# A change to a kernel

A Trainium2 kernel in raw Bass. Each change is traced through the code before it is run; then its result is given, and at the end why.

## The inputs

The reference program's inputs, by name, type and shape:

~~~text
x: float32 [1, 1024, 128]
ctx_1024: float32 [1, 6404, 128]
g_xattn: float32 [1]
g_ffn: float32 [1]
L0_xattn_Wq: float32 [128, 128]
L0_xattn_Wkv: float32 [16, 128]
L0_xattn_Wc: float32 [128, 128]
L0_ffn_rW1: float32 [128, 512]
L0_ffn_rb1: float32 [512]
L0_ffn_rW2: float32 [512, 512]
L0_ffn_rb2: float32 [512]
L0_ffn_rW3: float32 [512, 8]
L0_ffn_rb3: float32 [8]
L0_ffn_eW1: float32 [8, 128, 512]
L0_ffn_eb1: float32 [8, 512]
L0_ffn_eW2: float32 [8, 512, 128]
L0_ffn_eb2: float32 [8, 128]
~~~

## The kernel

This version passes the check below. Parts that the changes do not touch are left out, as marked.

~~~python
from contextlib import ExitStack
import concourse.bass as bass
from concourse import mybir
F32 = mybir.dt.float32
F32R = mybir.dt.float32r
BF16 = mybir.dt.bfloat16
U32 = mybir.dt.uint32
ALU = mybir.AluOpType
ACT = mybir.ActivationFunctionType
AX = mybir.AxisListType
P = 128
D = 128
TOK = 1024
NT = TOK // P
M = 6404
PAIRS = M // 2
NKV = -(-PAIRS // P)
TAIL = PAIRS - (NKV - 1) * P
H, DH = 16, 8
HALF = 512
NL = TOK // HALF
SCALE = 1.0 / (DH ** 0.5)
EPS = 1e-5
HID = 4 * D
KH = HID // P
E, TOPK = 8, 2
CAP = int(TOK / E * 1.25)
SLOTS = E * CAP
NS = SLOTS // P
NG, GH = 4, 4
RS = 32
W = 256
NQ = TOK // W
TQ = W // P
HB = HALF // W
NCH = 8
CH_ENDS = [2 * -(-PAIRS * (c + 1) // (2 * NCH)) for c in range(NCH)]
CHUNKS = [(0 if c == 0 else CH_ENDS[c - 1], CH_ENDS[c]) for c in range(NCH)]
CHUNK = max(e - b for b, e in CHUNKS)
MID = CHUNKS[NCH // 2][0]
NKG = -(-PAIRS // HALF)
LOWEST = -3.0e38
LEAD = 5
FAR = 16384.0
def program(nc, x, ctx_mem, g_xattn, g_ffn, Wq, Wkv, Wc, rW1, rb1, rW2, rb2, rW3, rb3, eW1, eb1, eW2, eb2, out):
    kv = ctx_mem.rearrange("a m d -> (a m) d")
    kv_pairs = ctx_mem.rearrange("a (r two) d -> (a r) (two d)", two=2)
    xf = x.rearrange("a l d -> (a l) d")
    outf = out.rearrange("a l d -> (a l) d")
    with ExitStack() as stack:
        def sb(name, shape, dt=F32):
            return stack.enter_context(nc.sbuf_tensor(name, shape, dt))
        def sem(name):
            return stack.enter_context(nc.semaphore(name))
        ps = stack.enter_context(nc.psum_tensor("ps", [P, 8 * HALF], F32))
        def bank(b, n=1):
            return ps[:, b * HALF:(b + n) * HALF]
        ident = sb("ident", [P, P])
# ... lines 59 to 61 left out
        consts = sb("consts", [P, HALF])
        C_WQ, C_WC, C_WKV, C_B, C_ROW = 0, 128, 256, 272, 320
        gates = sb("gates", [P, 2])
        xn = sb("xn", [P, NT, D])
        xnT = sb("xnT", [P, TOK])
# ... lines 67 to 83 left out
        def sba(name, shape, dt=F32):
            return attention.enter_context(nc.sbuf_tensor(name, shape, dt))
# ... lines 86 to 91 left out
        wc_nat = sba("wc_nat", [P, D])
        bias_nat = sba("bias_nat", [E * KH + 2 * KH + E, P])
        row10 = sba("row10", [1, E + 2])
        wq_rep = sba("wq_rep", [P, H, RS])
        wk_rep = sba("wk_rep", [P, GH, RS])
        kd_blk = sba("kd_blk", [P, GH, HALF], F32R)
        q_rows = sba("q_rows", [P, NG, TOK], F32R)
        with ExitStack() as early:
            gain = early.enter_context(nc.sbuf_tensor("gain", [P, 3, CHUNK], F32))
            q_nat = early.enter_context(nc.sbuf_tensor("q_nat", [P, NT, D], F32))
            q_a = early.enter_context(nc.sbuf_tensor("q_a", [P, HALF], F32R))
            pick_p = early.enter_context(nc.sbuf_tensor("pick_p", [P, NT, P], BF16))
            q_x = early.enter_context(nc.sbuf_tensor("q_x", [P, HALF], F32))
        k_blk = sba("k_blk", [P, GH, TOK], F32R)
        q_hi = sba("q_hi", [P, TOK], F32R)
        q_lo = sba("q_lo", [P, TOK], F32R)
        part_i = sba("part_i", [P, 1], mybir.dt.int32)
        best = sba("best", [P, 2, 2, 8])
        best8 = sba("best8", [P, 2, 2, 8])
        at8 = sba("at8", [P, 2, 2, 8], U32)
        later = sba("later", [P, 1])
        apart = sba("apart", [P, 1])
        at = sba("at", [P, 2], U32)
        pair = sba("pair", [P, 2, 2 * D])
        dot = sba("dot", [P, 2])
# ... lines 117 to 144 left out
        k_a = sba("k_a", [P, 2, P], F32R)
        rr = sba("rr", [P, 1])
        ge = sba("ge", [P, 8])
        q_low = sba("q_low", [P, 1])
        q_sgn = sba("q_sgn", [P, 1])
        k_low = sba("k_low", [P, 1])
        k_sgn = sba("k_sgn", [P, 1])
        k_one = sba("k_one", [P, 1])
        v_ext = sba("v_ext", [P, NT, RS])
        mx = sba("mx", [P, NT, H])
        nm_hi = shared[0:H, 0:TOK]
        nm_lo = shared[0:H, TOK:2 * TOK]
        kd_a = shared[:, 2 * TOK:2 * TOK + HALF]
        kv_flat = kv_nat[:].rearrange("p t two d -> p (t two d)")
        m_all = (kv_flat[:, 0:PAIRS], kv_flat[:, PAIRS:2 * PAIRS])
        probs = kv_flat[:, 0:8 * W].rearrange("p (a j l) -> p a j l", a=2, j=GH)
        av = kv_flat[:, 8 * W:16 * W].rearrange("p (a g l) -> p a g l", a=2, g=NG)
# ... lines 162 to 174 left out
        with ExitStack() as hidden:
            h1 = hidden.enter_context(nc.sbuf_tensor("h1", [P, KH, TOK], F32))
            h2 = hidden.enter_context(nc.sbuf_tensor("h2", [P, KH, TOK], F32))
# ... lines 178 to 224 left out
        s_const = sem("pool_consts");
# ... lines 226 to 229 left out
        s_kvT = sem("kv_transposed"); s_khi = sem("kvt_hi_ready"); s_klo = sem("kvt_lo_ready")
        s_sc = sem("scores_ready"); s_scd = sem("score_gains_product"); s_rl = sem("gains_ready"); s_qn = sem("q_nat_ready"); s_pair = [sem("pair0_gathered"), sem("pair1_gathered")]; s_kd = sem("pairs_differenced"); s_qnp = sem("q_nat_product"); s_dots = sem("pair_products_ready"); s_kz = sem("key_blocks_zeroed"); s_scu = sem("scores_used"); s_idx = sem("idx_ready")
        s_diag = sem("diag_ready"); s_row = sem("id_row_product"); s_rowc = sem("id_row_copied")
        s_q4 = sem("q_rows_product"); s_qa = sem("q_rows_rounded"); s_q4u = sem("q_rows_ready"); s_own = sem("own_row_ready"); s_at = sem("winning_pair_ready"); s_dot = sem("dot_ready"); s_hits = sem("hits_ready")
        s_first = sem("first_ready"); s_slot = sem("slots_product"); s_pk = sem("picks_ready")
        s_rows = sem("rows_product"); s_count = sem("row_count_ready"); s_idxc = sem("row_list_ready")
        s_mem = [sem(f"mem_gathered{j}") for j in range(4)]
# ... lines 237 to 243 left out
        s_dve = sem("dve_step"); s_dveb = sem("dve_attention_step"); s_pool = sem("pool_step")
# ... lines 245 to 256 left out
        KV_PIECE = 5
# ... lines 258 to 261 left out
        def turns(c):
            upto = [2 * -(-e // HALF) for _, e in CHUNKS] + [2 * NKG]
            return range(0 if c < 0 else upto[c], upto[c + 1])
        def max_jobs(T):
            units = H // (2 if T <= 4 else 1)
            jobs = []
            for i in range(NT):
                jobs += [(i, u) for u in range(units)]
                if i:
                    jobs.insert(len(jobs) - units + 1, (i - 1, None))
            return jobs + [(NT - 1, None)]
        def by_rise(T, m):
            return max_jobs(T)[m][1] is not None and m in jobs_at(T, -1)
        def place_of(T, m):
            return m % (4 if m in jobs_at(T, -1) else 2)
        def rises_before(T, m):
            return sum(by_rise(T, k) for k in range(m))
        def heads_of(T, unit):
            hu = 2 if T <= 4 else 1
            g, j = divmod(unit * hu, GH)
            return g, j, j + hu
        def max_turns(T):
            jobs = max_jobs(T)
            return [jobs.index((TQ * (q + 1) - 1, None)) + 1 for q in range(NQ)]
        def jobs_at(T, step):
            n, steps = len(max_jobs(T)), NQ * NG * T
            def upto(x):
                return min(n, max_turns(T)[0] + LEAD + -(-(x + 1) * n // steps))
            return range(0 if step < 0 else upto(step - 1), upto(step))
        HIDDEN_AT = {0: [(1, 0)], 1: [(1, 1), (1, 2)], 2: [(1, 3)], 4: [(2, 0)], 6: [(2, 1)], 8: [(2, 2)]}
        def by_count(eng, emit):
            with eng.register("rows_" + str(eng.engine).split(".")[-1]) as reg:
                eng.wait_ge(s_count, 1)
                eng.reg_load(reg, n_rows[0:1, 0:1])
                n = eng.snap(reg, min_val=1, max_val=TOK)
                with eng.If(n <= 3 * P):
                    emit(3)
                with eng.Else():
                    with eng.If(n <= 4 * P):
                        emit(4)
                    with eng.Else():
                        emit(NT)
        @block.sync
        def _(sp):
# ... lines 306 to 312 left out
            sp.dma_start(kv_nat[0:TAIL, NKV - 1].rearrange("p two d -> p (two d)"),
                         kv_pairs[(NKV - 1) * P:PAIRS, :]).then_inc(s_kv[5], 16)
            sp.dma_start(rw1_sb[:], rW1).then_inc(s_w, 16)
            sp.dma_start(rw2_sb[:], rW2.rearrange("(k p) n -> p k n", p=P)).then_inc(s_w, 16)
            sp.dma_start(rw3_sb[:], rW3.rearrange("(k p) n -> p k n", p=P)).then_inc(s_w, 16)
            sp.dma_start(ew1_sb[:], eW1.rearrange("e c h -> c e h")).then_inc(s_w, 16)
            sp.dma_start(ew2_sb[:], eW2.rearrange("e (k p) c -> p e k c", p=P)).then_inc(s_w, 16)
            def minus_max_rows(T):
                for q, done in enumerate(max_turns(T)):
                    sp.wait_ge(s_p1u, done)
                    cols = slice(q * W, (q + 1) * W)
                    for r, src in ((3 * DH, nm_hi), (3 * DH + 1, nm_lo)):
                        sp.dma_start(q_rows[r:P:RS, :, cols].bitcast(F32), src[:, cols].bitcast(F32)
                                     ).then_inc(s_nmrow[q], 16)
# ... lines 327 to 333 left out
        def _(pool):
            n = [0]
            def link(ins):
                n[0] += 1
                ins.then_inc(s_pool, 1)
                pool.wait_ge(s_pool, n[0])
# ... lines 340 to 363 left out
            link(pool.tensor_scalar(thr[:], iota1[:, 0:NS], float(P), -float(P), ALU.mult, ALU.add))
            link(pool.iota(part_i[:], pattern=[[0, 1]], base=0, channel_multiplier=1))
            link(pool.tensor_copy(rr[:], part_i[:]))
            for j in range(1, GH):
                link(pool.tensor_scalar(ge[:, j:j + 1], rr[:], float(RS), -float(RS), ALU.is_ge, ALU.mult))
                link(pool.tensor_tensor(rr[:], rr[:], ge[:, j:j + 1], ALU.add))
            for k, r in enumerate((DH, 2 * DH, 3 * DH, 3 * DH + 2)):
                link(pool.tensor_scalar(ge[:, 4 + k:5 + k], rr[:], float(r), None, ALU.is_ge))
            link(pool.tensor_tensor(q_low[:], ge[:, 4:5], ge[:, 5:6], ALU.subtract))
            link(pool.tensor_tensor(k_low[:], ge[:, 5:6], ge[:, 6:7], ALU.subtract))
            link(pool.tensor_tensor(k_one[:], ge[:, 6:7], ge[:, 7:8], ALU.subtract))
            link(pool.tensor_scalar(q_sgn[:], q_low[:], -2.0, 1.0, ALU.mult, ALU.add))
            link(pool.tensor_scalar(k_sgn[:], k_low[:], -2.0, 1.0, ALU.mult, ALU.add))
            link(pool.memset(wq_rep[:], 0.0))
            pool.memset(wk_rep[:], 0.0).then_inc(s_const, 1)
            link(pool.memset(all_b[:], 1.0))
            link(pool.tensor_copy(below_b[:], below[:]))
            link(pool.memset(first[:], 0.0))
            link(pool.memset(seen_f[:], 0.0))
            link(pool.memset(hits_a[:], 0.0))
            pool.memset(v_ext[:], 0.0)
            pool.memset(kd_blk[:].bitcast(F32), 0.0)
            def low_queries(k):
                g, half = k // NL, k % NL
                pool.wait_ge(s_qa, k + 1)
                pool.tensor_tensor(q_rows[:, g, half * HALF:(half + 1) * HALF], q_x[:], q_a[:].bitcast(F32), ALU.add
                                   ).then_inc(s_q4u, 1)
            def index_of(i):
                link(pool.tensor_copy(at_f[:], at[:, i % 2:i % 2 + 1]))
                pool.wait_ge(s_dot, i + 1)
                link(pool.tensor_scalar(odd[:], dot[:, i % 2:i % 2 + 1], 0.0, None, ALU.is_gt))
                link(pool.tensor_scalar(idxf[:, i:i + 1], at_f[:], 2.0, odd[:, 0:1], ALU.mult, ALU.add))
                if i:
                    pool.wait_ge(s_row, i)
                pool.tensor_scalar(diag[:], ident[:], idxf[:, i:i + 1], None, ALU.mult).then_inc(s_diag, 1)
            def own_row(i):
                pool.wait_ge(s_rowc, i + 1)
                if i:
                    pool.wait_ge(s_hits, i)
                pool.tensor_tensor(own[:], id_row[:, i * P:(i + 1) * P], not_earlier[:], ALU.add).then_inc(s_own, 1)
            def first_of(i):
                pool.wait_ge(s_hits, i + 1)
                link(pool.tensor_tensor(hits_a[:, i:i + 1], hits_a[:, i:i + 1], hits_b[:, i:i + 1], ALU.add))
                link(pool.tensor_scalar(first[:, i:i + 1], hits_a[:, i:i + 1], 0.0, None, ALU.is_equal))
                pool.tensor_tensor(seen_f[:, i + 1:i + 2], seen_f[:, i:i + 1], first[:, i:i + 1], ALU.add
                                   ).then_inc(s_first, 1)
                pool.wait_ge(s_first, i + 1)
            for i in range(NT):
                if i >= 1:
                    low_queries(i - 1)
                if i >= 2:
                    own_row(i - 2)
                if i >= 1:
                    index_of(i - 1)
                if i >= 2:
                    first_of(i - 2)
                if i == NT - 1:
                    own_row(i - 1)
                b2 = i % 2
                pool.wait_ge(s_at, i + 1)
                pool.indirect_dma_start(out=pair[:, b2, :], out_offset=None, in_=kv_pairs,
                                        in_offset=bass.IndirectOffsetOnAxis(ap=at[:, b2:b2 + 1], axis=0)
                                        ).then_inc(s_pair[b2], 16)
                if i == NT - 1:
                    low_queries(NT - 1)
                    break
                pool.wait_ge(s_pair[b2], 16 * (i // 2 + 1))
                link(pool.tensor_tensor(pair[:, b2, D:], pair[:, b2, D:], pair[:, b2, 0:D], ALU.subtract))
                pool.wait_ge(s_qn, i // 4 + 1)
                pool.tensor_tensor(pair[:, b2, 0:D], pair[:, b2, D:], q_nat[:, i, :], ALU.mult).then_inc(s_dots, 1)
            first_of(NT - 2)
            def gather(T):
                pool.wait_ge(s_idxc, 1)
                for t in range(T):
                    if t >= 4:
                        pool.wait_ge(s_mT, t - 3)
                    pool.indirect_dma_start(out=mem[:, t, :], out_offset=None, in_=kv,
                                            in_offset=bass.IndirectOffsetOnAxis(ap=row_u[:, t:t + 1], axis=0)
                                            ).then_inc(s_mem[t % 4], 16)
                    if t == 2:
                        pool.memset(k_blk[:].bitcast(F32)[:, :, 0:T * P], 0.0).then_inc(s_kz, 1)
# ... lines 445 to 467 left out
        def _(act):
# ... lines 469 to 480 left out
            def round_kv(jobs):
                for k in jobs:
                    g, part = divmod(k, 2)
                    act.wait_ge(s_kvT, k + 1)
                    cols = slice(g * HALF, min((g + 1) * HALF, PAIRS))
                    act.copy(kvt_hi[part][:, cols], ps[:, (6 + part) * HALF:(6 + part) * HALF + cols.stop - cols.start]
                             ).then_inc(s_khi, 1)
            def copy_turned(half):
                act.wait_ge(s_xT, half + 1)
                act.copy(xnT[:, half * HALF:(half + 1) * HALF], bank(q_bank[half])).then_inc(s_xTs, 1)
            def round_q(half):
                act.wait_ge(s_qp, half + 1)
                act.copy(q_hi[:, half * HALF:(half + 1) * HALF], bank(q_bank[half])).then_inc(s_qhi, 1)
            def copy_q_nat(half):
                act.wait_ge(s_qnp, half + 1)
                act.copy(q_nat[:, 4 * half:4 * half + 4, :], bank(6).rearrange("p (t e) -> p t e", t=4)).then_inc(s_qn, 1)
# ... lines 497 to 501 left out
            round_kv(turns(0))
            def index_row(i):
                act.wait_ge(s_row, i + 1)
                act.copy(id_row[:, i * P:(i + 1) * P], ps[:, 6 * HALF:6 * HALF + P]).then_inc(s_rowc, 1)
            def side_jobs(i):
                if i >= 2:
                    index_row(i - 2)
                act.wait_ge(s_q4, i)
                if i >= 2:
                    act.wait_ge(s_q4u, i - 1)
                act.activation(q_x[:], bank(7), ACT.Identity, scale=q_low[:, 0:1])
                act.activation(q_a[:], bank(7), ACT.Identity, scale=q_sgn[:, 0:1]).then_inc(s_qa, 1)
            for i in range(NT):
                for c, (start, end) in enumerate(CHUNKS):
                    if i == 0 and c:
# ... lines 517 to 522 left out
                    act.activation(gain[:, m % 3, 0:end - start], ps[:, b:b + end - start], ACT.Relu).then_inc(s_rl, 1)
                    if c == 2 and i >= 1:
                        side_jobs(i)
                    if i == 1 and c == 1:
                        copy_turned(1)
                    if i == 1 and c == 4:
                        round_q(1)
                    if i == 1 and c == 7:
                        copy_q_nat(1)
                if i == 0:
                    copy_q_nat(0)
                    act.wait_ge(s_cT, 2)
                    act.copy(consts[:, D:C_ROW + 10], ps[:, 7 * HALF + D:7 * HALF + C_ROW + 10]).then_inc(s_cs, 1)
                    act.wait_ge(s_cs, 2)
                    act.activation(gates[:], consts[:, C_ROW + E:C_ROW + E + 2], ACT.Tanh).then_inc(s_cs, 1)
                    act.wait_ge(s_const, 4)
                    act.copy(wk_rep[:, :, 0:3 * DH].rearrange("p j (r d) -> p j r d", r=3),
                             consts[:, C_WKV:C_WKV + DH].unsqueeze(1).unsqueeze(1).broadcast_to([P, GH, 3, DH])
                             ).then_inc(s_cs, 1)
                    act.copy(wq_rep[:, :, 0:3 * DH].rearrange("p h (r d) -> p h r d", r=3),
                             consts[:, C_WQ:C_WQ + D].rearrange("p (h d) -> p h d", h=H).unsqueeze(2)
                             .broadcast_to([P, H, 3, DH])).then_inc(s_cs, 1)
            side_jobs(NT)
            index_row(NT - 1)
            def hidden_rows(layer, half, k):
                src, done, to, c = ((s_h1, s_h1s, h1, C_B + E * KH) if layer == 1 else
                                    (s_h2, s_h2s, h2, C_B + E * KH + KH))
                n = KH * half + k
                act.wait_ge(src, n + 1)
                act.activation(to[:, k, half * HALF:(half + 1) * HALF], bank(n % 4), ACT.Relu,
                               bias=consts[:, c + k:c + k + 1]).then_inc(done, 1)
# ... lines 554 to 569 left out
                def rise_of(m):
                    if by_rise(T, m):
                        act.wait_ge(s_p1d, rises_before(T, m) + 1)
                        w = (2 if T <= 4 else 1) * T * P // 2
                        b = (2 * place_of(T, m) + 1) * HALF
                        act.activation(rise[:, place_of(T, m), 0:w], ps[:, b:b + w], ACT.Relu).then_inc(s_p1r, 1)
                for m in jobs_at(T, -1):
                    rise_of(m)
                def copy_av(group):
                    q, g = divmod(group, NG)
                    act.wait_ge(s_avd, (group + 1) * T)
                    if q >= 2:
                        act.wait_ge(s_avT, TQ * (q - 1))
                    act.copy(av[:, q % 2, g, :], ps[:, 6 * HALF:6 * HALF + W]).then_inc(s_avc, 1)
# ... lines 584 to 650 left out
        def _(dve):
            n = [0]
            def link(ins):
                n[0] += 1
                ins.then_inc(s_dve, 1)
                dve.wait_ge(s_dve, n[0])
            def normalise(src, tiles, phase):
                dve.wait_ge(s_rstd, phase)
                for i in tiles:
                    dve.tensor_scalar(xn[:, i, :], src[:, i, :], mv[:, i, 0:1], rstd[:, i:i + 1],
                                      ALU.subtract, ALU.mult).then_inc(s_xn, 1)
# ... lines 662 to 676 left out
            def kvt_lows(jobs):
                for k in jobs:
                    g, part = divmod(k, 2)
                    dve.wait_ge(s_khi, k + 1)
                    cols = slice(g * HALF, min((g + 1) * HALF, PAIRS))
                    dve.tensor_tensor(kvt_lo[part][:, cols], ps[:, (6 + part) * HALF:(6 + part) * HALF + cols.stop - cols.start],
                                      kvt_hi[part][:, cols], ALU.subtract).then_inc(s_klo, 1)
            def low_q(half):
                dve.wait_ge(s_qhi, half + 1)
                cols = slice(half * HALF, (half + 1) * HALF)
                dve.tensor_tensor(q_lo[:, cols], bank(q_bank[half]), q_hi[:, cols], ALU.subtract).then_inc(s_qlo, 1)
# ... lines 688 to 691 left out
            def dot_of(i):
                dve.wait_ge(s_dots, i + 1)
                dve.tensor_reduce(dot[:, i % 2:i % 2 + 1], pair[:, i % 2, 0:D], AX.X, ALU.add).then_inc(s_dot, 1)
            def hits_of(i):
                if i:
                    dve.wait_ge(s_diag, i + 1)
                    dve.wait_ge(s_rowc, i)
                    dve.wait_ge(s_hits, i)
                    dve.tensor_scalar(junk[:, P:P + i * P], id_row[:, 0:i * P], idxf[:, i:i + 1], 0.0, ALU.is_equal,
                                      ALU.add, accum_out=hits_a[:, i:i + 1])
                dve.wait_ge(s_own, i + 1)
                dve.tensor_scalar(junk[:, 0:P], own[:], idxf[:, i:i + 1], 0.0, ALU.is_equal, ALU.add,
                                  accum_out=hits_b[:, i:i + 1]).then_inc(s_hits, 1)
            kvt_lows(turns(0))
            for i in range(NT):
                b2 = i % 2
                for c, (start, end) in enumerate(CHUNKS):
                    if i == 0 and c:
                        kvt_lows(turns(c))
                    m = i * NCH + c
                    if c == 0 and i >= 2:
                        dve.wait_ge(s_idx, 2 * i - 2)
                    dve.wait_ge(s_sc, m + 1)
                    dve.wait_ge(s_rl, m + 1)
                    b = 2 * (m % 3) * HALF
                    dve.tensor_tensor_reduce(out=m_all[b2][:, start:end], in0=ps[:, b:b + end - start],
                                             in1=gain[:, m % 3, 0:end - start], scale=1.0, scalar=LOWEST,
                                             op0=ALU.add, op1=ALU.max, accum_out=best[:, b2, c // 4, c % 4:c % 4 + 1]).then_inc(s_scu, 1)
                    if c % 4 == 3:
                        half = slice(0, MID) if c == 3 else slice(MID, PAIRS)
                        if i >= 2 and c == 3:
                            dve.wait_ge(s_at, i - 1)
                        dve.wait_ge(s_scu, m + 1)
                        link(dve.max(best8[:, b2, c // 4, :], best[:, b2, c // 4, :]))
                        dve.max_index(at8[:, b2, c // 4, :], best8[:, b2, c // 4, :], m_all[b2][:, half]).then_inc(s_idx, 1)
                    if c == NCH - 1:
                        n[0] += 1
                        dve.tensor_tensor(later[:], best8[:, b2, 1, 0:1], best8[:, b2, 0, 0:1], ALU.is_gt).then_inc(s_dve, 1)
                        dve.wait_ge(s_idx, 2 * i + 2)
                        link(dve.scalar_tensor_tensor(out=apart[:], in0=at8[:, b2, 1, 0:1], scalar=float(MID),
                                                      in1=at8[:, b2, 0, 0:1], op0=ALU.add, op1=ALU.subtract))
                        dve.scalar_tensor_tensor(out=at[:, b2:b2 + 1], in0=apart[:], scalar=later[:, 0:1],
                                                 in1=at8[:, b2, 0, 0:1], op0=ALU.mult, op1=ALU.add).then_inc(s_at, 1)
                    if i == 1 and c == 4:
                        low_q(1)
                    if c == 5 and i >= 1:
                        dot_of(i - 1)
                    if c == 6 and i >= 2:
                        hits_of(i - 2)
            hits_of(NT - 2)
            i, b2 = NT - 1, (NT - 1) % 2
            dve.wait_ge(s_pair[b2], 16 * NT // 2)
            link(dve.tensor_tensor(pair[:, b2, D:], pair[:, b2, D:], pair[:, b2, 0:D], ALU.subtract))
            link(dve.tensor_tensor(pair[:, b2, 0:D], pair[:, b2, D:], q_nat[:, i, :], ALU.mult))
# ... lines 746 to 792 left out
                def link(ins):
                    n[0] += 1
                    ins.then_inc(s_dveb, 1)
                    dve.wait_ge(s_dveb, n[0])
# ... lines 797 to 998 left out
            def out_rows(c):
                t, b = slice(2 * c, 2 * c + 2), combine_at(2 * c)
                low = ps[:, b:b + HALF].rearrange("p (t k d) -> p t k d", t=2, k=2)[:, :, 1, :]
                dve.wait_ge(s_acc, c + 1)
                dve.tensor_tensor(fin[:, t, :], low, acc[:, t, :], ALU.add).then_inc(s_fin, 2)
# ... lines 1004 to 1012 left out
        def _(pe):
# ... lines 1014 to 1017 left out
            def turn_kv(jobs):
                for k in jobs:
                    g, part = divmod(k, 2)
                    if k >= 2:
                        pe.wait_ge(s_klo, k - 1)
                    for t in range(4 * g, min(4 * g + 4, NKV)):
                        pe.wait_ge(s_kd, t // KV_PIECE + 1)
                        r = P if t < NKV - 1 else TAIL
                        col = (6 + part) * HALF + (t - 4 * g) * P
                        last = pe.transpose(ps[:, col:col + r], kv_nat[0:r, t, part, :], ident[0:r, 0:r])
                    last.then_inc(s_kvT, 1)
            def turn_x(half):
                pe.wait_ge(s_xn, 4 * (half + 1))
                for t in range(4):
                    last = pe.transpose(ps[:, q_bank[half] * HALF + t * P:q_bank[half] * HALF + (t + 1) * P],
                                        xn[:, 4 * half + t, :], ident[:])
                last.then_inc(s_xT, 1)
            def project_q(half):
                pe.wait_ge(s_xTs, half + 1)
                pe.matmul(bank(q_bank[half]), consts[:, C_WQ:C_WQ + D], xnT[:, half * HALF:(half + 1) * HALF],
                          start=True, stop=True).then_inc(s_qp, 1)
            def project_q_nat(half):
                pe.wait_ge(s_qlo, half + 1)
                for t in range(4):
                    last = pe.matmul(ps[:, 6 * HALF + t * P:6 * HALF + (t + 1) * P],
                                     xnT[:, half * HALF + t * P:half * HALF + (t + 1) * P], consts[:, C_WQ:C_WQ + D],
                                     start=True, stop=True)
                last.then_inc(s_qnp, 1)
# ... lines 1046 to 1052 left out
            def small_operands():
                pe.wait_ge(s_const, 2)
                pe.wait_ge(s_small, 16 * 9)
                pe.wait_ge(s_klo, 2 * NKG)
                pe.transpose(ps[:, b7 + C_WC:b7 + C_WC + D], wc_nat[:], ident[:])
                pe.transpose(ps[:, b7 + C_WKV:b7 + C_WKV + 2 * DH], wkv_nat[:], ident[0:2 * DH, 0:2 * DH])
                nb = E * KH + 2 * KH + E
                pe.transpose(ps[:, b7 + C_B:b7 + C_B + nb], bias_nat[:], ident[0:nb, 0:nb])
                pe.matmul(ps[:, b7 + C_ROW:b7 + C_ROW + 10], ones[0:1, :], row10[:], start=True, stop=True
                          ).then_inc(s_cT, 1)
            def index_row(i):
                pe.wait_ge(s_diag, i + 1)
                if i:
                    pe.wait_ge(s_rowc, i)
                else:
                    pe.wait_ge(s_qn, NL)
                pe.matmul(ps[:, 6 * HALF:6 * HALF + P], ones[:], diag[:], start=True, stop=True).then_inc(s_row, 1)
            def side_jobs(i):
                if i >= 2:
                    index_row(i - 2)
                g, half = (i - 1) // NL, (i - 1) % NL
                pe.wait_ge(s_cs, 5)
                if i >= 2:
                    pe.wait_ge(s_qa, i - 1)
                pe.matmul(bank(7), wq_rep[:, GH * g:GH * (g + 1), :].rearrange("p j r -> p (j r)"),
                          xnT[:, half * HALF:(half + 1) * HALF], start=True, stop=True).then_inc(s_q4, 1)
            for i in range(NT):
                q_h, q_l = q_hi[:, i * P:(i + 1) * P], q_lo[:, i * P:(i + 1) * P]
                for c, (start, end) in enumerate(CHUNKS):
# ... lines 1082 to 1090 left out
                    for part, done in ((1, s_scd), (0, s_sc)):
# ... lines 1092 to 1095 left out
                        pe.matmul(o, q_h, lo, start=False, stop=False)
                        pe.matmul(o, q_l, hi, start=False, stop=True).then_inc(done, 1)
                    if c == 2 and i >= 1:
                        side_jobs(i)
                    if i == 1 and c == 0:
                        pe.wait_ge(s_qn, 1)
                        turn_x(1)
                    if i == 1 and c == 3:
# ... lines 1104 to 1108 left out
                    project_q_nat(0)
                    small_operands()
            side_jobs(NT)
            index_row(NT - 1)
            pe.wait_ge(s_first, NT)
            pe.wait_ge(s_rowc, NT)
            sl = ps[:, 6 * HALF + P:6 * HALF + P + NT + 1]
# ... lines 1116 to 1137 left out
            def turn_xn(half):
                pe.wait_ge(s_xn, NT + 4 * (half + 1))
                for t in range(4):
                    last = pe.transpose(ps[:, (4 + half) * HALF + t * P:(4 + half) * HALF + (t + 1) * P],
                                        xn[:, 4 * half + t, :], ident[:])
                last.then_inc(s_xT, 1)
            def attention_pe(T):
# ... lines 1145 to 1165 left out
                          ).then_inc(s_kdp, 1)
                pe.wait_ge(s_kb, T)
                pe.wait_ge(s_kdb, 1)
                pe.wait_ge(s_q4u, NT)
                jobs, steps, n = max_jobs(T), NG * T, 0
                hu = 2 if T <= 4 else 1
                def weigh(u):
                    group, t = divmod(u, T)
                    pe.wait_ge(s_ex, (GH // HB) * (u + 1))
                    if t == 0 and group:
                        pe.wait_ge(s_avc, group)
                    for j in range(GH):
                        last = pe.matmul(ps[RS * j:RS * (j + 1), 6 * HALF:6 * HALF + W], v_ext[:, t, :],
                                         probs[:, u % 2, j, :], start=(t == 0), stop=(t == T - 1),
                                         skip_group_check=True)
                    last.then_inc(s_avd, 1)
# ... lines 1182 to 1269 left out
            def router_products(tiles):
                for i in tiles:
                    pe.wait_ge(s_h2s, KH * (i // 4 + 1))
                    for c in range(KH):
                        o = (6 + i // 4) * HALF + (i % 4) * E
                        last = pe.matmul(ps[:, o:o + E], h2[:, c, i * P:(i + 1) * P],
                                         rw3_sb[:, c, :], start=(c == 0), stop=(c == KH - 1))
                    last.then_inc(s_r, 1)
# ... lines 1278 to 1355 left out
_INS = ['x', 'ctx_1024', 'g_xattn', 'g_ffn', 'L0_xattn_Wq', 'L0_xattn_Wkv', 'L0_xattn_Wc', 'L0_ffn_rW1', 'L0_ffn_rb1',
        'L0_ffn_rW2', 'L0_ffn_rb2', 'L0_ffn_rW3', 'L0_ffn_rb3', 'L0_ffn_eW1', 'L0_ffn_eb1', 'L0_ffn_eW2', 'L0_ffn_eb2']
def kernel(**inputs):
# ... lines 1359 to 1364 left out
    for name in _INS:
        a = _np.ascontiguousarray(inputs[name])
        arrays[f"in_{name}_dram"] = a
        args.append(nc.dram_tensor(f"in_{name}_dram", a.shape, _mybir.dt.from_np(a.dtype), kind="ExternalInput").ap())
    args.append(nc.dram_tensor("out_0_dram", (1, TOK, D), _mybir.dt.float32, kind="ExternalOutput").ap())
# ... lines 1370 to 1373 left out
~~~

## The check

Each version is built for the chip and then run in the instruction-level simulator with its race detector on. The run must end, and the outputs must be finite and agree with the reference within bounds. A version can fail by a data race, a semaphore race, a deadlock, NaN or inf, wrong values, a read of memory that it has not written, or a refusal by the build. The simulator fills memory that was never written with NaN and refuses most reads of bytes that still belong to an earlier tile.

## Change 1, to the kernel above

~~~diff
--- before.py
+++ after.py
@@ -40,6 +40,8 @@
 MID = CHUNKS[NCH // 2][0]
 NKG = -(-PAIRS // HALF)
 LOWEST = -3.0e38
+SEARCHED = NT - 2
+STEP = CHUNKS[1][1] - CHUNKS[1][0]
 LEAD = 5
 FAR = 16384.0
 def program(nc, x, ctx_mem, g_xattn, g_ffn, Wq, Wkv, Wc, rW1, rb1, rW2, rb2, rW3, rb3, eW1, eb1, eW2, eb2, out):
@@ -92,24 +94,26 @@
         wc_nat = sba("wc_nat", [P, D])
         bias_nat = sba("bias_nat", [E * KH + 2 * KH + E, P])
         row10 = sba("row10", [1, E + 2])
-        wq_rep = sba("wq_rep", [P, H, RS])
         wk_rep = sba("wk_rep", [P, GH, RS])
         kd_blk = sba("kd_blk", [P, GH, HALF], F32R)
         q_rows = sba("q_rows", [P, NG, TOK], F32R)
         with ExitStack() as early:
             gain = early.enter_context(nc.sbuf_tensor("gain", [P, 3, CHUNK], F32))
             q_nat = early.enter_context(nc.sbuf_tensor("q_nat", [P, NT, D], F32))
-            q_a = early.enter_context(nc.sbuf_tensor("q_a", [P, HALF], F32R))
+            sel_hi = early.enter_context(nc.sbuf_tensor("sel_hi", [P, H, RS], F32R))
+            sel_lo = early.enter_context(nc.sbuf_tensor("sel_lo", [P, H, RS], F32R))
             pick_p = early.enter_context(nc.sbuf_tensor("pick_p", [P, NT, P], BF16))
-            q_x = early.enter_context(nc.sbuf_tensor("q_x", [P, HALF], F32))
         k_blk = sba("k_blk", [P, GH, TOK], F32R)
         q_hi = sba("q_hi", [P, TOK], F32R)
         q_lo = sba("q_lo", [P, TOK], F32R)
         part_i = sba("part_i", [P, 1], mybir.dt.int32)
-        best = sba("best", [P, 2, 2, 8])
+        best = sba("best", [P, 2, 3, 8])
         best8 = sba("best8", [P, 2, 2, 8])
         at8 = sba("at8", [P, 2, 2, 8], U32)
         later = sba("later", [P, 1])
+        chunk8 = sba("chunk8", [P, 2, 8], U32)
+        chunk_row = sba("chunk_row", [P, 2], U32)
+        first_row = sba("first_row", [P, 1])
         apart = sba("apart", [P, 1])
         at = sba("at", [P, 2], U32)
         pair = sba("pair", [P, 2, 2 * D])
@@ -145,8 +149,6 @@
         k_a = sba("k_a", [P, 2, P], F32R)
         rr = sba("rr", [P, 1])
         ge = sba("ge", [P, 8])
-        q_low = sba("q_low", [P, 1])
-        q_sgn = sba("q_sgn", [P, 1])
         k_low = sba("k_low", [P, 1])
         k_sgn = sba("k_sgn", [P, 1])
         k_one = sba("k_one", [P, 1])
@@ -155,6 +157,8 @@
         nm_hi = shared[0:H, 0:TOK]
         nm_lo = shared[0:H, TOK:2 * TOK]
         kd_a = shared[:, 2 * TOK:2 * TOK + HALF]
+        chosen = kd_blk[:].bitcast(F32)[:, 0:2, 0:CHUNK]
+        m_rows = [nc.dram_tensor(f"m_rows{i}", [P * NCH, CHUNK], F32) for i in range(SEARCHED)]
         kv_flat = kv_nat[:].rearrange("p t two d -> p (t two d)")
         m_all = (kv_flat[:, 0:PAIRS], kv_flat[:, PAIRS:2 * PAIRS])
         probs = kv_flat[:, 0:8 * W].rearrange("p (a j l) -> p a j l", a=2, j=GH)
@@ -230,7 +234,7 @@
         s_kvT = sem("kv_transposed"); s_khi = sem("kvt_hi_ready"); s_klo = sem("kvt_lo_ready")
         s_sc = sem("scores_ready"); s_scd = sem("score_gains_product"); s_rl = sem("gains_ready"); s_qn = sem("q_nat_ready"); s_pair = [sem("pair0_gathered"), sem("pair1_gathered")]; s_kd = sem("pairs_differenced"); s_qnp = sem("q_nat_product"); s_dots = sem("pair_products_ready"); s_kz = sem("key_blocks_zeroed"); s_scu = sem("scores_used"); s_idx = sem("idx_ready")
         s_diag = sem("diag_ready"); s_row = sem("id_row_product"); s_rowc = sem("id_row_copied")
-        s_q4 = sem("q_rows_product"); s_qa = sem("q_rows_rounded"); s_q4u = sem("q_rows_ready"); s_own = sem("own_row_ready"); s_at = sem("winning_pair_ready"); s_dot = sem("dot_ready"); s_hits = sem("hits_ready")
+        s_q4 = sem("q_rows_product"); s_qa = sem("q_rows_ready"); s_cr = sem("best_chunk_ready"); s_mst = [sem(f"m_rows_stored{i}") for i in range(SEARCHED)]; s_ch = [sem("chunk0_gathered"), sem("chunk1_gathered")]; s_own = sem("own_row_ready"); s_at = sem("winning_pair_ready"); s_dot = sem("dot_ready"); s_hits = sem("hits_ready")
         s_first = sem("first_ready"); s_slot = sem("slots_product"); s_pk = sem("picks_ready")
         s_rows = sem("rows_product"); s_count = sem("row_count_ready"); s_idxc = sem("row_list_ready")
         s_mem = [sem(f"mem_gathered{j}") for j in range(4)]
@@ -317,6 +321,11 @@
             sp.dma_start(rw3_sb[:], rW3.rearrange("(k p) n -> p k n", p=P)).then_inc(s_w, 16)
             sp.dma_start(ew1_sb[:], eW1.rearrange("e c h -> c e h")).then_inc(s_w, 16)
             sp.dma_start(ew2_sb[:], eW2.rearrange("e (k p) c -> p e k c", p=P)).then_inc(s_w, 16)
+            for i in range(SEARCHED):
+                for c in range(NCH):
+                    sp.wait_ge(s_scu, i * NCH + c + 1)
+                    sp.dma_start(m_rows[i].rearrange("(p c) k -> p c k", c=NCH)[:, c, :],
+                                 m_all[i % 2][:, c * STEP:c * STEP + CHUNK]).then_inc(s_mst[i], 16)
             def minus_max_rows(T):
                 for q, done in enumerate(max_turns(T)):
                     sp.wait_ge(s_p1u, done)
@@ -364,17 +373,17 @@
             link(pool.tensor_scalar(thr[:], iota1[:, 0:NS], float(P), -float(P), ALU.mult, ALU.add))
             link(pool.iota(part_i[:], pattern=[[0, 1]], base=0, channel_multiplier=1))
             link(pool.tensor_copy(rr[:], part_i[:]))
+            pool.tensor_scalar(first_row[:], rr[:], float(NCH), None, ALU.mult).then_inc(s_const, 1)
             for j in range(1, GH):
                 link(pool.tensor_scalar(ge[:, j:j + 1], rr[:], float(RS), -float(RS), ALU.is_ge, ALU.mult))
                 link(pool.tensor_tensor(rr[:], rr[:], ge[:, j:j + 1], ALU.add))
             for k, r in enumerate((DH, 2 * DH, 3 * DH, 3 * DH + 2)):
                 link(pool.tensor_scalar(ge[:, 4 + k:5 + k], rr[:], float(r), None, ALU.is_ge))
-            link(pool.tensor_tensor(q_low[:], ge[:, 4:5], ge[:, 5:6], ALU.subtract))
             link(pool.tensor_tensor(k_low[:], ge[:, 5:6], ge[:, 6:7], ALU.subtract))
             link(pool.tensor_tensor(k_one[:], ge[:, 6:7], ge[:, 7:8], ALU.subtract))
-            link(pool.tensor_scalar(q_sgn[:], q_low[:], -2.0, 1.0, ALU.mult, ALU.add))
             link(pool.tensor_scalar(k_sgn[:], k_low[:], -2.0, 1.0, ALU.mult, ALU.add))
-            link(pool.memset(wq_rep[:], 0.0))
+            link(pool.memset(sel_hi[:].bitcast(F32), 0.0))
+            link(pool.memset(sel_lo[:].bitcast(F32), 0.0))
             pool.memset(wk_rep[:], 0.0).then_inc(s_const, 1)
             link(pool.memset(all_b[:], 1.0))
             link(pool.tensor_copy(below_b[:], below[:]))
@@ -382,12 +391,25 @@
             link(pool.memset(seen_f[:], 0.0))
             link(pool.memset(hits_a[:], 0.0))
             pool.memset(v_ext[:], 0.0)
-            pool.memset(kd_blk[:].bitcast(F32), 0.0)
-            def low_queries(k):
-                g, half = k // NL, k % NL
-                pool.wait_ge(s_qa, k + 1)
-                pool.tensor_tensor(q_rows[:, g, half * HALF:(half + 1) * HALF], q_x[:], q_a[:].bitcast(F32), ALU.add
-                                   ).then_inc(s_q4u, 1)
+            def gather_chunk(i):
+                b2 = i % 2
+                pool.wait_ge(s_cr, i + 1)
+                pool.wait_ge(s_mst[i], 16 * NCH)
+                pool.indirect_dma_start(out=chosen[:, b2, :], out_offset=None, in_=m_rows[i][:, :],
+                                        in_offset=bass.IndirectOffsetOnAxis(ap=chunk_row[:, b2:b2 + 1], axis=0)
+                                        ).then_inc(s_ch[b2], 16)
+            def gather_pair(i):
+                b2 = i % 2
+                pool.wait_ge(s_at, i + 1)
+                pool.indirect_dma_start(out=pair[:, b2, :], out_offset=None, in_=kv_pairs,
+                                        in_offset=bass.IndirectOffsetOnAxis(ap=at[:, b2:b2 + 1], axis=0)
+                                        ).then_inc(s_pair[b2], 16)
+            def products_of(i):
+                b2 = i % 2
+                pool.wait_ge(s_pair[b2], 16 * (i // 2 + 1))
+                link(pool.tensor_tensor(pair[:, b2, D:], pair[:, b2, D:], pair[:, b2, 0:D], ALU.subtract))
+                pool.wait_ge(s_qn, i // 4 + 1)
+                pool.tensor_tensor(pair[:, b2, 0:D], pair[:, b2, D:], q_nat[:, i, :], ALU.mult).then_inc(s_dots, 1)
             def index_of(i):
                 link(pool.tensor_copy(at_f[:], at[:, i % 2:i % 2 + 1]))
                 pool.wait_ge(s_dot, i + 1)
@@ -408,30 +430,28 @@
                 pool.tensor_tensor(seen_f[:, i + 1:i + 2], seen_f[:, i:i + 1], first[:, i:i + 1], ALU.add
                                    ).then_inc(s_first, 1)
                 pool.wait_ge(s_first, i + 1)
-            for i in range(NT):
-                if i >= 1:
-                    low_queries(i - 1)
+            for i in range(1, NT):
                 if i >= 2:
+                    products_of(i - 2)
+                if i - 1 < SEARCHED:
+                    gather_chunk(i - 1)
+                else:
+                    products_of(i - 1)
+                if i >= 2:
+                    index_of(i - 2)
                     own_row(i - 2)
-                if i >= 1:
+                if i - 1 < SEARCHED:
+                    gather_pair(i - 1)
+                else:
                     index_of(i - 1)
                 if i >= 2:
                     first_of(i - 2)
                 if i == NT - 1:
                     own_row(i - 1)
-                b2 = i % 2
-                pool.wait_ge(s_at, i + 1)
-                pool.indirect_dma_start(out=pair[:, b2, :], out_offset=None, in_=kv_pairs,
-                                        in_offset=bass.IndirectOffsetOnAxis(ap=at[:, b2:b2 + 1], axis=0)
-                                        ).then_inc(s_pair[b2], 16)
-                if i == NT - 1:
-                    low_queries(NT - 1)
-                    break
-                pool.wait_ge(s_pair[b2], 16 * (i // 2 + 1))
-                link(pool.tensor_tensor(pair[:, b2, D:], pair[:, b2, D:], pair[:, b2, 0:D], ALU.subtract))
-                pool.wait_ge(s_qn, i // 4 + 1)
-                pool.tensor_tensor(pair[:, b2, 0:D], pair[:, b2, D:], q_nat[:, i, :], ALU.mult).then_inc(s_dots, 1)
+                if i >= SEARCHED:
+                    gather_pair(i)
             first_of(NT - 2)
+            pool.memset(kd_blk[:].bitcast(F32), 0.0)
             def gather(T):
                 pool.wait_ge(s_idxc, 1)
                 for t in range(T):
@@ -504,13 +524,9 @@
                 act.wait_ge(s_row, i + 1)
                 act.copy(id_row[:, i * P:(i + 1) * P], ps[:, 6 * HALF:6 * HALF + P]).then_inc(s_rowc, 1)
             def side_jobs(i):
-                if i >= 2:
-                    index_row(i - 2)
+                g, half = (i - 1) // NL, (i - 1) % NL
                 act.wait_ge(s_q4, i)
-                if i >= 2:
-                    act.wait_ge(s_q4u, i - 1)
-                act.activation(q_x[:], bank(7), ACT.Identity, scale=q_low[:, 0:1])
-                act.activation(q_a[:], bank(7), ACT.Identity, scale=q_sgn[:, 0:1]).then_inc(s_qa, 1)
+                act.copy(q_rows[:, g, half * HALF:(half + 1) * HALF], bank(7)).then_inc(s_qa, 1)
             for i in range(NT):
                 for c, (start, end) in enumerate(CHUNKS):
                     if i == 0 and c:
@@ -523,6 +539,8 @@
                     act.activation(gain[:, m % 3, 0:end - start], ps[:, b:b + end - start], ACT.Relu).then_inc(s_rl, 1)
                     if c == 2 and i >= 1:
                         side_jobs(i)
+                    if c == 5 and i >= 2:
+                        index_row(i - 2)
                     if i == 1 and c == 1:
                         copy_turned(1)
                     if i == 1 and c == 4:
@@ -535,14 +553,16 @@
                     act.copy(consts[:, D:C_ROW + 10], ps[:, 7 * HALF + D:7 * HALF + C_ROW + 10]).then_inc(s_cs, 1)
                     act.wait_ge(s_cs, 2)
                     act.activation(gates[:], consts[:, C_ROW + E:C_ROW + E + 2], ACT.Tanh).then_inc(s_cs, 1)
-                    act.wait_ge(s_const, 4)
+                    act.wait_ge(s_const, 5)
                     act.copy(wk_rep[:, :, 0:3 * DH].rearrange("p j (r d) -> p j r d", r=3),
                              consts[:, C_WKV:C_WKV + DH].unsqueeze(1).unsqueeze(1).broadcast_to([P, GH, 3, DH])
                              ).then_inc(s_cs, 1)
-                    act.copy(wq_rep[:, :, 0:3 * DH].rearrange("p h (r d) -> p h r d", r=3),
-                             consts[:, C_WQ:C_WQ + D].rearrange("p (h d) -> p h d", h=H).unsqueeze(2)
-                             .broadcast_to([P, H, 3, DH])).then_inc(s_cs, 1)
+                    head_dims = ident[:].rearrange("p (h d) -> p h d", h=H)
+                    for r in (0, 2):
+                        act.copy(sel_hi[:, :, r * DH:(r + 1) * DH], head_dims).then_inc(s_cs, 1)
+                    act.copy(sel_lo[:, :, DH:2 * DH], head_dims).then_inc(s_cs, 1)
             side_jobs(NT)
+            index_row(NT - 2)
             index_row(NT - 1)
             def hidden_rows(layer, half, k):
                 src, done, to, c = ((s_h1, s_h1s, h1, C_B + E * KH) if layer == 1 else
@@ -703,6 +723,16 @@
                 dve.tensor_scalar(junk[:, 0:P], own[:], idxf[:, i:i + 1], 0.0, ALU.is_equal, ALU.add,
                                   accum_out=hits_b[:, i:i + 1]).then_inc(s_hits, 1)
             kvt_lows(turns(0))
+            def best_of(i, c):
+                if i < SEARCHED:
+                    return best[:, i % 2, 0, c:c + 1]
+                return best[:, i % 2, 1 + c // 4, c % 4:c % 4 + 1]
+            def find_in_chunk(i):
+                b2 = i % 2
+                dve.wait_ge(s_ch[b2], 16 * (i // 2 + 1))
+                link(dve.max_index(at8[:, b2, 0, :], best8[:, b2, 0, :], chosen[:, b2, :]))
+                dve.scalar_tensor_tensor(out=at[:, b2:b2 + 1], in0=chunk8[:, b2, 0:1], scalar=float(STEP),
+                                         in1=at8[:, b2, 0, 0:1], op0=ALU.mult, op1=ALU.add).then_inc(s_at, 1)
             for i in range(NT):
                 b2 = i % 2
                 for c, (start, end) in enumerate(CHUNKS):
@@ -710,34 +740,43 @@
                         kvt_lows(turns(c))
                     m = i * NCH + c
                     if c == 0 and i >= 2:
-                        dve.wait_ge(s_idx, 2 * i - 2)
+                        dve.wait_ge(s_at, i - 1)
                     dve.wait_ge(s_sc, m + 1)
                     dve.wait_ge(s_rl, m + 1)
                     b = 2 * (m % 3) * HALF
                     dve.tensor_tensor_reduce(out=m_all[b2][:, start:end], in0=ps[:, b:b + end - start],
                                              in1=gain[:, m % 3, 0:end - start], scale=1.0, scalar=LOWEST,
-                                             op0=ALU.add, op1=ALU.max, accum_out=best[:, b2, c // 4, c % 4:c % 4 + 1]).then_inc(s_scu, 1)
-                    if c % 4 == 3:
-                        half = slice(0, MID) if c == 3 else slice(MID, PAIRS)
-                        if i >= 2 and c == 3:
-                            dve.wait_ge(s_at, i - 1)
+                                             op0=ALU.add, op1=ALU.max, accum_out=best_of(i, c)).then_inc(s_scu, 1)
+                    if c == 2 and i >= 2:
+                        dot_of(i - 2)
+                    if c == 5 and 1 <= i <= SEARCHED:
+                        find_in_chunk(i - 1)
+                    if c == 3 and i >= SEARCHED:
                         dve.wait_ge(s_scu, m + 1)
-                        link(dve.max(best8[:, b2, c // 4, :], best[:, b2, c // 4, :]))
-                        dve.max_index(at8[:, b2, c // 4, :], best8[:, b2, c // 4, :], m_all[b2][:, half]).then_inc(s_idx, 1)
-                    if c == NCH - 1:
-                        n[0] += 1
-                        dve.tensor_tensor(later[:], best8[:, b2, 1, 0:1], best8[:, b2, 0, 0:1], ALU.is_gt).then_inc(s_dve, 1)
-                        dve.wait_ge(s_idx, 2 * i + 2)
-                        link(dve.scalar_tensor_tensor(out=apart[:], in0=at8[:, b2, 1, 0:1], scalar=float(MID),
-                                                      in1=at8[:, b2, 0, 0:1], op0=ALU.add, op1=ALU.subtract))
-                        dve.scalar_tensor_tensor(out=at[:, b2:b2 + 1], in0=apart[:], scalar=later[:, 0:1],
-                                                 in1=at8[:, b2, 0, 0:1], op0=ALU.mult, op1=ALU.add).then_inc(s_at, 1)
-                    if i == 1 and c == 4:
-                        low_q(1)
-                    if c == 5 and i >= 1:
+                        link(dve.max(best8[:, b2, 0, :], best[:, b2, 1, :]))
+                        dve.max_index(at8[:, b2, 0, :], best8[:, b2, 0, :], m_all[b2][:, 0:MID]).then_inc(s_idx, 1)
+                    if c == 5 and i > SEARCHED:
                         dot_of(i - 1)
                     if c == 6 and i >= 2:
                         hits_of(i - 2)
+                    if i == 1 and c == 4:
+                        low_q(1)
+                dve.wait_ge(s_scu, (i + 1) * NCH)
+                if i < SEARCHED:
+                    link(dve.max(best8[:, b2, 0, :], best[:, b2, 0, :]))
+                    link(dve.max_index(chunk8[:, b2, :], best8[:, b2, 0, :], best[:, b2, 0, :]))
+                    dve.wait_ge(s_const, 4)
+                    dve.tensor_tensor(chunk_row[:, b2:b2 + 1], chunk8[:, b2, 0:1], first_row[:], ALU.add).then_inc(s_cr, 1)
+                else:
+                    link(dve.max(best8[:, b2, 1, :], best[:, b2, 2, :]))
+                    dve.max_index(at8[:, b2, 1, :], best8[:, b2, 1, :], m_all[b2][:, MID:PAIRS]).then_inc(s_idx, 1)
+                    n[0] += 1
+                    dve.tensor_tensor(later[:], best8[:, b2, 1, 0:1], best8[:, b2, 0, 0:1], ALU.is_gt).then_inc(s_dve, 1)
+                    dve.wait_ge(s_idx, 2 * (i - SEARCHED + 1))
+                    link(dve.scalar_tensor_tensor(out=apart[:], in0=at8[:, b2, 1, 0:1], scalar=float(MID),
+                                                  in1=at8[:, b2, 0, 0:1], op0=ALU.add, op1=ALU.subtract))
+                    dve.scalar_tensor_tensor(out=at[:, b2:b2 + 1], in0=apart[:], scalar=later[:, 0:1],
+                                             in1=at8[:, b2, 0, 0:1], op0=ALU.mult, op1=ALU.add).then_inc(s_at, 1)
             hits_of(NT - 2)
             i, b2 = NT - 1, (NT - 1) % 2
             dve.wait_ge(s_pair[b2], 16 * NT // 2)
@@ -1068,14 +1107,15 @@
                     pe.wait_ge(s_qn, NL)
                 pe.matmul(ps[:, 6 * HALF:6 * HALF + P], ones[:], diag[:], start=True, stop=True).then_inc(s_row, 1)
             def side_jobs(i):
-                if i >= 2:
-                    index_row(i - 2)
                 g, half = (i - 1) // NL, (i - 1) % NL
-                pe.wait_ge(s_cs, 5)
+                heads, cols = slice(GH * g, GH * (g + 1)), slice(half * HALF, (half + 1) * HALF)
+                pe.wait_ge(s_cs, 7)
+                pe.wait_ge(s_qlo, half + 1)
                 if i >= 2:
                     pe.wait_ge(s_qa, i - 1)
-                pe.matmul(bank(7), wq_rep[:, GH * g:GH * (g + 1), :].rearrange("p j r -> p (j r)"),
-                          xnT[:, half * HALF:(half + 1) * HALF], start=True, stop=True).then_inc(s_q4, 1)
+                pe.matmul(bank(7), sel_hi[:, heads, :].rearrange("p j r -> p (j r)"), q_hi[:, cols], start=True, stop=False)
+                pe.matmul(bank(7), sel_lo[:, heads, :].rearrange("p j r -> p (j r)"), q_lo[:, cols], start=False, stop=True
+                          ).then_inc(s_q4, 1)
             for i in range(NT):
                 q_h, q_l = q_hi[:, i * P:(i + 1) * P], q_lo[:, i * P:(i + 1) * P]
                 for c, (start, end) in enumerate(CHUNKS):
@@ -1097,6 +1137,8 @@
                         pe.matmul(o, q_l, hi, start=False, stop=True).then_inc(done, 1)
                     if c == 2 and i >= 1:
                         side_jobs(i)
+                    if c == 5 and i >= 2:
+                        index_row(i - 2)
                     if i == 1 and c == 0:
                         pe.wait_ge(s_qn, 1)
                         turn_x(1)
@@ -1109,6 +1151,7 @@
                     project_q_nat(0)
                     small_operands()
             side_jobs(NT)
+            index_row(NT - 2)
             index_row(NT - 1)
             pe.wait_ge(s_first, NT)
             pe.wait_ge(s_rowc, NT)
@@ -1166,7 +1209,7 @@
                           ).then_inc(s_kdp, 1)
                 pe.wait_ge(s_kb, T)
                 pe.wait_ge(s_kdb, 1)
-                pe.wait_ge(s_q4u, NT)
+                pe.wait_ge(s_qa, NT)
                 jobs, steps, n = max_jobs(T), NG * T, 0
                 hu = 2 if T <= 4 else 1
                 def weigh(u):
~~~

### Trace

1. Hunks in order.
 - Constants: SEARCHED = 6, and STEP = CHUNKS[1] width.
 - SBUF: `wq_rep`, `q_a`, `q_x`, `q_low`, `q_sgn` go. `sel_hi`, `sel_lo`, `chunk8`, `chunk_row`, `first_row` come, and `best` grows to [P,2,3,8].
 - `chosen` aliases `kd_blk`; six DRAM tensors `m_rows` are added.
 - Semaphores: `s_q4u` goes; `s_cr`, `s_mst[6]`, `s_ch[2]` come.
 - SP: 48 stores of `m_all`.
 - Pool: `first_row` is added, the tile loop is reordered, and the `kd_blk` memset moves to its end.
 - ACT: a plain copy of bank 7 into `q_rows`, `index_row` moved to c == 5, and selector copies.
 - DVE: a chunk search for tiles 0..5 and the old search for 6 and 7.
 - PE: two selector matmuls into bank 7, and `index_row` at c == 5.

2. Chunk arithmetic. PAIRS = 3202. CH_ENDS = 402, 802, 1202, 1602, 2002, 2402, 2802, 3202, so CHUNK = 402, STEP = 400, MID = 1602. A store reads `c*STEP:c*STEP+CHUNK`: c=0 is 0..402, c=4 is 1600..2002, c=7 is 2800..3202. Each window ends at its chunk's end and includes two columns of the previous chunk, already written. The next reduce starts at 400c+402, outside the window. Could the overlap give a wrong index? A winning value in it would also be the earlier chunk's maximum, and `max_index` over `best` takes the earlier chunk. `at = chunk*400 + index` is exact.

3. DRAM rows. `(p c) k` puts row 8p+c at partition p, chunk c. `first_row` = 8p and `chunk_row` = chunk + 8p, at most 1023 of 1024 rows. `chunk8` is U32 and `first_row` F32 in one DVE add; the Trainium skill states fp32 compute with integers exact below 2^24. The row is 1608 bytes and `chosen` is [P,2,402] inside [P,4,512].

4. `s_const`. The old fourth increment was the `wk_rep` memset. The new `first_row` increment is fourth and the memset fifth. DVE waits 4 and ACT waits 5; PE waits for at most 2. `first_row` reads `rr`, then rr is rewritten only after a linked `is_ge`, so this overwrite follows the read. The selector memsets are linked before increment 5, and ident was made earlier.

5. `s_cs`. Two increments precede the gates, then gates 3, `wk_rep` 4, `sel_hi` 5 and 6, `sel_lo` 7. PE waits for 7. The count agrees.

6. Query rows. `sel_hi[p,h,r*8+d] = ident[p,8h+d]` for r=0,2, and `sel_lo` for r=1. Output row 32j+8r+d is then q_hi, q_lo, q_hi, and rows 24..31 are zero. The old sum gave round(q) for r=0,2 and q-round(q) for r=1. These agree to rounding. Both operands of each matmul are F32R, written by rounding copies or a zero memset. PE waits `s_qlo` half+1: side job 1 uses half 0, side job 2 half 1, whose `low_q(1)` ran in tile 1; side job 8 has g=3, half=1. Bank 7 reuse waits `s_qa`, i-1.

7. `m_all` overwrite. Does tile 2 overwrite m_all[0] while SP still reads it? DVE waits `s_at >= 1` at c == 0. That increment needed `s_ch[0] >= 16`, which needed `s_mst[0] >= 128`, all eight stores complete. Tile 7 waits for 6, so tile 5's stores have landed. Each DMA wait is for the full total.

8. Chunk slot reuse. gather_chunk(2) refills chosen[0]. Pool had already waited `s_at >= 1` in gather_pair(0), after find_in_chunk(0) was linked. chunk_row[0], rewritten at the end of tile 2, was read by a gather whose `s_ch` DVE waited for in tile 1. chunk8[0] was read by the update counted in `s_at`.

9. Reuse of `at`. find_in_chunk(k) writes after `s_ch` for k, and index_of(k-2) is linked on Pool before gather_chunk(k). For k=6, DVE's hits_of(4) waits `s_diag >= 5`, issued after the linked copy of `at`; for k=7, hits_of(5) waits 6. That closes both direct-search tiles.

10. `pair` and `dot`. gather_pair(k) for k=2 comes after index_of(1), which waited `s_dot >= 2`, so dot_of(0) finished. gather_pair(6) follows index_of(4), with `s_dot >= 5`. gather_pair(7) follows index_of(6), with 7. The tail waits `16*8//2` = 64, and slot 1 receives tiles 1,3,5,7: 64.

11. Cycle test, tile 2. Pool: products_of(0), gather_chunk(1), index_of(0). DVE supplies dot 0 at c == 2. PE reaches its c == 5 scores before `index_row(0)`, and ACT its c == 5 gain before its copy, so find_in_chunk(1) at DVE c == 5 is fed. hits_of(0) at c == 6 waits own row 0, which depends on those index rows only. No cycle.

12. Last trips. i=7: products 5 and 6, dot 5 at c == 2, dot 6 at c == 5; index_of(6) waits `s_row` 6 from PE tile 7 c == 5. own_row(6) needs the index row after side_jobs(8), whose inputs need no Pool work from these trips. It ends.

13. Search in tiles 6 and 7. `s_idx` reaches 2 then 4, and the waits are 2 and 4. `best8[:, b2, 0]` is rewritten at c == 3 after the prior find in that slot. Columns 4..7 of best planes 1 and 2 need the unprinted initial fill, which the old search needed too; whether it covers the new plane is in left-out lines.

14. `early` storage. The two 2048-byte selectors replace `q_a` and `q_x`; the region stays 15064 bytes under the 16384-byte `k_blk`. PE's last selector read precedes its row products in order, and Pool's `k_blk` memset waits `s_idxc` behind those. SBUF falls overall.

15. `kd_blk`. The late memset follows `s_at` 6 and all chunk gathers, so `chosen` is dead. Do key writers follow it? It precedes the `k_blk` memset that raises `s_kz`; the writers' waits lie in left-out attention lines and cannot be settled. `m_rows[i].rearrange` on a DRAM handle is an accepted form for a tensor.

16. Forecast. No printed line yields a fault. The riskiest new access is the reuse of `m_all` under SP's stores, closed by `dve.wait_ge(s_at, i - 1)` through `s_ch` and `s_mst`. Residual doubt lies in the late `kd_blk` memset and the fill of `best`. A pass is expected.

Verdict before the run: it passes the check (chance of passing: 77 in 100).

### Result

The version passed the check. It also gave the right result on a Trainium2 chip.

## Why change 1 passed

A near version was refused by the build:

~~~text
AssertionError: tensor_tensor on nc.gpsimd: max with in0 dt.float32, in1 dt.float32 and out dt.float32 has no Pool-engine datapath: with a floating-point out the Pool engine runs only pow, or add, subtract and mult on floating-point inputs (neuron-cc: NCC_IBIR766 "the Pool engine only supports pow/add/subtract/mult for float TensorTensor", or NCC_IXCG966 / NCC_IXCG083 when in0 is a 32- or 64-bit integer); use nc.vector.tensor_tensor
  line 1411, in kernel: program(nc, *args)
  line 335, in program: @block.gpsimd
  line 429, in _: fold(i - 1)
  line 391, in fold: pool.tensor_tensor(m_all[b2][:, k * FOLD:(k + 1) * FOLD], m_all[b2][:, k * FOLD:(k + 1) * FOLD],
~~~

From that version to this one (the hunks that bear on the fault; 12 others are left out):

~~~diff
--- before.py
+++ after.py
@@ -320,4 +322,9 @@
             sp.dma_start(ew1_sb[:], eW1.rearrange("e c h -> c e h")).then_inc(s_w, 16)
             sp.dma_start(ew2_sb[:], eW2.rearrange("e (k p) c -> p e k c", p=P)).then_inc(s_w, 16)
+            for i in range(SEARCHED):
+                for c in range(NCH):
+                    sp.wait_ge(s_scu, i * NCH + c + 1)
+                    sp.dma_start(m_rows[i].rearrange("(p c) k -> p c k", c=NCH)[:, c, :],
+                                 m_all[i % 2][:, c * STEP:c * STEP + CHUNK]).then_inc(s_mst[i], 16)
             def minus_max_rows(T):
                 for q, done in enumerate(max_turns(T)):
@@ -384,11 +392,11 @@
             link(pool.memset(hits_a[:], 0.0))
             pool.memset(v_ext[:], 0.0)
-            pool.memset(kd_blk[:].bitcast(F32), 0.0)
-            def fold(i):
+            def gather_chunk(i):
                 b2 = i % 2
-                for k in range(2):
-                    pool.wait_ge(s_barred, 2 * i + k + 1)
-                    pool.tensor_tensor(m_all[b2][:, k * FOLD:(k + 1) * FOLD], m_all[b2][:, k * FOLD:(k + 1) * FOLD],
-                                       m_all[b2][:, MID + k * FOLD:MID + (k + 1) * FOLD], ALU.max).then_inc(s_fold, 1)
+                pool.wait_ge(s_cr, i + 1)
+                pool.wait_ge(s_mst[i], 16 * NCH)
+                pool.indirect_dma_start(out=chosen[:, b2, :], out_offset=None, in_=m_rows[i][:, :],
+                                        in_offset=bass.IndirectOffsetOnAxis(ap=chunk_row[:, b2:b2 + 1], axis=0)
+                                        ).then_inc(s_ch[b2], 16)
             def gather_pair(i):
                 b2 = i % 2
@@ -426,6 +434,6 @@
                 if i >= 2:
                     products_of(i - 2)
-                if i - 1 < FOLDED:
-                    fold(i - 1)
+                if i - 1 < SEARCHED:
+                    gather_chunk(i - 1)
                 else:
                     products_of(i - 1)
@@ -722,11 +724,14 @@
                                   accum_out=hits_b[:, i:i + 1]).then_inc(s_hits, 1)
             kvt_lows(turns(0))
-            def find_folded(i):
+            def best_of(i, c):
+                if i < SEARCHED:
+                    return best[:, i % 2, 0, c:c + 1]
+                return best[:, i % 2, 1 + c // 4, c % 4:c % 4 + 1]
+            def find_in_chunk(i):
                 b2 = i % 2
-                dve.wait_ge(s_fold, 2 * i + 2)
-                dve.max_index(at8[:, b2, 0, :], best8[:, b2, 0, :], m_all[b2][:, 0:MID]).then_inc(s_idx, 1)
-                dve.wait_ge(s_idx, i + 1 + (i == FOLDED - 1))
-                dve.scalar_tensor_tensor(out=at[:, b2:b2 + 1], in0=at8[:, b2, 0, 0:1], scalar=float(MID),
-                                         in1=shift[:, b2:b2 + 1], op0=ALU.add, op1=ALU.add).then_inc(s_at, 1)
+                dve.wait_ge(s_ch[b2], 16 * (i // 2 + 1))
+                link(dve.max_index(at8[:, b2, 0, :], best8[:, b2, 0, :], chosen[:, b2, :]))
+                dve.scalar_tensor_tensor(out=at[:, b2:b2 + 1], in0=chunk8[:, b2, 0:1], scalar=float(STEP),
+                                         in1=at8[:, b2, 0, 0:1], op0=ALU.mult, op1=ALU.add).then_inc(s_at, 1)
             for i in range(NT):
                 b2 = i % 2
~~~

The easiest place to break is the reuse of `m_all`. SP stores eight windows of it per tile, and two tiles later DVE writes the same half. `dve.wait_ge(s_at, i - 1)` holds that write back. Before tile 2 it needs `s_at` at 1, which follows `s_ch[0]` at 16, and Pool issues that gather only after `pool.wait_ge(s_mst[i], 16 * NCH)`, that is 128. All eight stores have then landed: the DMA skill page says that only the full count shows this.

The near version reduced the search on Pool instead. `fold` called `pool.tensor_tensor` over two halves of `m_all` with `ALU.max`, float32 in and out. The message states the deciding rule: with a floating-point output, Pool's `tensor_tensor` runs only pow, or add, subtract and mult on floating-point inputs. The build refused it, so no schedule of the near version ran.

`gather_chunk` takes the place of `fold`. Pool issues an indirect DMA of the winning 402-column row into `chosen`, and the comparison stays on DVE, where `find_in_chunk` runs `dve.max_index`. The new Pool arithmetic among the printed lines is one `tensor_scalar` with `ALU.mult` and memsets; its remaining `tensor_tensor` calls use subtract, mult and add. Removing the `s_mst` wait was not run.

The trace in hindsight. The forecast was right. Step 7 decided it, with steps 8 to 12 closing slot reuse and the waits. Two slips: step 2 says each window "includes two columns of the previous chunk"; window 0..402 of c=0 has none, and only c=1 to 7 have two. Step 6 says that the matmul operands are "written by rounding copies or a zero memset"; `q_lo` is written by a DVE `tensor_tensor` with `ALU.subtract` in `low_q`, into an F32R tensor. Both conclusions stand. No step tested whether each Pool operation is legal for float operands, which is where the near version failed; the new code keeps to accepted ones. Steps 13 and 15 rested on left-out lines. The simulator run met neither an unwritten read from the fill of `best` nor a race from the late `kd_blk` memset, and the chip result was right.

To carry over. When a search or reduction is moved between engines, check each ALU operation against what the new engine accepts for that dtype, such as float max on Pool. When it goes through DRAM instead, follow the full store count to the wait that lets the source buffer be overwritten.
